# A change to a kernel

A Trainium2 kernel in raw Bass. Each change is traced through the code before it is run; then its result is given, and at the end why.

## The inputs

From the reference program:

~~~python
kernel_name = 'mk_recurrent_d2_jaxref_r8_b454f6'
~~~

The reference program's inputs, by name, type and shape:

~~~text
L0_attn_x: float32 [8, 1024, 128]
L0_attn_time_decay: float32 [128]
L0_attn_time_first: float32 [128]
L0_attn_time_shift: float32 [1, 1, 128]
L0_attn_Wk: float32 [128, 128]
L0_attn_Wv: float32 [128, 128]
L0_attn_Wr: float32 [128, 128]
L0_attn_Wck: float32 [512, 128]
L0_attn_Wcv: float32 [128, 512]
L0_attn_Wcr: float32 [128, 128]
L0_attn_ln1_w: float32 [128]
L0_attn_ln1_b: float32 [128]
L0_attn_ln2_w: float32 [128]
L0_attn_ln2_b: float32 [128]
L0_ffn_cn_w1: float32 [128, 128]
L0_ffn_cn_b1: float32 [128]
L0_ffn_cn_w2: float32 [128, 64]
L0_ffn_cn_b2: float32 [64]
L0_ffn_cn_w3: float32 [64, 32]
L0_ffn_cn_b3: float32 [32]
L0_ffn_cn_w4: float32 [32, 1]
L0_ffn_cn_b4: float32 [1]
L0_ffn_gc_w1: float32 [128, 64]
L0_ffn_gc_b1: float32 [64]
L0_ffn_gc_w2: float32 [64, 32]
L0_ffn_gc_b2: float32 [32]
L0_ffn_gc_w3: float32 [32, 1]
L0_ffn_gc_b3: float32 [1]
L0_ffn_adaptive_range: float32 [1]
L1_attn_wavelengths: float32 [128]
L1_attn_phase_bias: float32 [128]
L1_attn_Wq: float32 [128, 128]
L1_attn_bq: float32 [128]
L1_attn_Wk: float32 [128, 128]
L1_attn_bk: float32 [128]
L1_attn_Wv: float32 [128, 128]
L1_attn_bv: float32 [128]
L1_attn_Wo: float32 [128, 128]
L1_attn_bo: float32 [128]
L1_ffn_wqkv: float32 [2, 128, 1536]
L1_ffn_q_scale: float32 [2, 64]
L1_ffn_k_scale: float32 [2, 64]
L1_ffn_wo: float32 [2, 512, 128]
L1_ffn_ln_g: float32 [2, 128]
L1_ffn_ln_b: float32 [2, 128]
L1_ffn_w1: float32 [2, 128, 682]
L1_ffn_b1: float32 [2, 682]
L1_ffn_w2: float32 [2, 341, 128]
L1_ffn_b2: float32 [2, 128]
~~~

## The kernel

This version passes the check below. Parts that the changes do not touch are left out, as marked.

~~~python
from contextlib import ExitStack
import numpy as np
import concourse.bass as bass
from concourse import mybir
from concourse.alu_op_type import AluOpType as ALU
F32 = mybir.dt.float32
BF16 = mybir.dt.bfloat16
ACT = mybir.ActivationFunctionType
AX = mybir.AxisListType.X
B, T, D = 8, 1024, 128
P = 128
NT = T // P
HALF = 512
LAYERS = 2
HEADS, DH, WIN = 8, 64, 64
INNER = HEADS * DH
PAIRS = HEADS // 2
HID = int(D * 4 * 2 / 3)
CHUNKS = [(0, 128), (128, 128), (256, HID - 256)]
KEYS = P + WIN
EPS = 1e-5
QK_SCALE = 8.0
CYCLES = 3
FF = 4 * D
TWO_PI = 6.283185307179586
# ... lines 26 to 28 left out
ROUND = 12582912.0
PI_IN = float(np.nextafter(np.float32(np.pi), np.float32(0)))
FRONT = {}
# ... lines 32 to 38 left out
FRONT_COLS = _at
VEC = {n: i for i, n in enumerate(
    ["ln1_w", "ln1_b", "ln2_w", "ln2_b", "ts", "u", "cn_b1", "cn_b2", "cn_b3", "cn_b4",
     "gc_b1", "gc_b2", "gc_b3", "ar", "wave", "phase", "bq", "bk", "bv", "bo"])}
CST = {n: i for i, n in enumerate(["eps", "eps_sq", "tiny", "ln_1024", "half_pi"])}
DER = {n: i for i, n in enumerate(
    ["neg_ts", "one_plus_ts", "one_minus_ts", "half_gc_b3", "half_cn_b4", "ar7", "ar3",
     "inv_wave", "theta_q0", "theta_k0", "wave_eps", "half_u"])}
LVEC = {n: i for i, n in enumerate(
    ["qs", "qs_r", "ks", "ks_r", "ln_g", "ln_b", "b1a0", "b1a1", "b1a2", "b1g0", "b1g1", "b1g2", "b2"])}
C_ID, C_TW, C_PAIR, C_HEAD = slice(0, 128), slice(128, 256), slice(256, 384), slice(384, 386)
C_CST = 386
CONST_COLS = C_CST + len(CST)
WQK_COLS = 4 * PAIRS * P
LAYER_COLS = WQK_COLS + INNER + PAIRS * D
MLP_COLS = 2 * HID + len(CHUNKS) * D
class Signal:
    def __init__(self, ctx, nc, name, per, raised=0):
        self.sem = ctx.enter_context(nc.semaphore(name))
        self.per = per
        self.raised = raised
    def at(self, turn, n):
        return turn * self.per + n + self.raised
def build(nc, x_d, front_d, vec_d, layer_d, mlp_d, lvec_d, const_d, table_d, mask_d, out_d):
    ctx = ExitStack()
    with ctx:
        def sb(name, shape, dt=F32):
            return ctx.enter_context(nc.sbuf_tensor(name, shape, dt))
# ... lines 67 to 75 left out
        ident = const[:, C_ID]
# ... lines 77 to 81 left out
        def w(name, rows=P):
            return front[0:rows, FRONT[name]]
        def v(name, rows=P):
            return vec[0:rows, VEC[name]:VEC[name] + 1]
        def dv(name):
            return der[:, DER[name]:DER[name] + 1]
        def cst(name):
            return const[:, C_CST + CST[name]:C_CST + CST[name] + 1]
        def lv(name, rows=P):
            return lvec[0:rows, LVEC[name]:LVEC[name] + 1]
# ... lines 92 to 94 left out
        s_att = sb("s_att", [P, T])
# ... lines 96 to 112 left out
        aa = sb("aa", [P, T + 1])
        h_pad = sb("h_pad", [P, T + 1])
        def as_t(a):
            return a[:, 0:T].rearrange("p (n d) -> p n d", n=NT)
        xn_tt, hn_tt, y_tt = as_t(top), as_t(e_b), as_t(z_c)
        relus = [k_c, v_c, aa, top]
        work = sb("work", [P, 5 * T])
        at = [0]
        def cut(cols):
            at[0] += cols
            return work[:, at[0] - cols:at[0]]
        rot = cut(4 * T).rearrange("p (i k n) -> p i k n", i=2, k=4)
        rn_k = cut(T).rearrange("p (i n) -> p i n", i=2)
        out_tt, gate_c, o_tt = as_t(work[:, 0:T]), work[:, T:2 * T], as_t(work[:, 2 * T:3 * T])
        att_c = work[:, 3 * T:4 * T]
        at[0] = 0
        pt_win = cut(3 * HALF).rearrange("p (i e c k) -> p i e c k", i=3, e=2, c=2)
        mean_c = sb("mean_c", [P, 1])
        g1 = sb("g1", [P, 1])
# ... lines 132 to 138 left out
        ln_t = as_t(big)
        ln_c = big[:, T:2 * T]
        gelus = big[:, 2 * T:2 * T + 3 * HALF].rearrange("p (i n) -> p i n", i=3)
        ff = sb("ff", [P, PAIRS, T])
        v_win = sb("v_win", [P, NT, HEADS, DH])
        squares = ff[:, 0:2, :].rearrange("p i (k n) -> p i k n", k=2)
        v_att = sb("v_att", [P, NT, D + 1])
        p_win = sb("p_win", [P, 3, 2, 2 * P])
        h_s = sb("h_s", [P, T])
        rn_q = sb("rn_q", [P, PAIRS * NT * 2])
        top_s = sb("top_s", [P, 4, 2])
        neg_top = sb("neg_top", [P, 4, 2])
        den = sb("den", [P, 4, 2])
        rden = sb("rden", [P, 4, 2])
        rden_att = sb("rden_att", [P, NT])
        ps = ctx.enter_context(nc.psum_tensor("ps", [P, 8, HALF], F32))
        def both(n):
            return ps[:, n:n + 2, :]
        def flat(a):
            return a[:, :, :].rearrange("p (c n) d -> p c (n d)", c=2)
        def halves(a):
            return a.rearrange("p (c n) -> p c n", c=2)
        def sig(name, per=1, raised=0):
            return Signal(ctx, nc, name, per, raised)
# ... lines 163 to 190 left out
        y_in, x_mid_done = sig("y_in"), sig("x_mid_done")
# ... lines 192 to 196 left out
        pv_ps, pv_r, pv_sb = sig("pv_ps", NT), sig("pv_r", NT), sig("pv_sb", NT)
        at_ps, at_sb, ao_ps, ao_sb = sig("at_ps"), sig("at_sb"), sig("ao_ps"), sig("ao_sb")
        gate1, prod1, prod1_ps, out_done = sig("gate1"), sig("prod1", 2), sig("prod1_ps"), sig("out_done", raised=1)
        UNITS = 2 * len(CHUNKS)
        JOBS = PAIRS * 2
        STEPS = PAIRS * NT
        LAG = 3
        TAIL_SLOTS = 4 + UNITS
        shifted = sig("shifted", 2)
        qk4_ps, vw_ps, vw_sb = sig("qk4_ps", 4 * JOBS), sig("vw_ps", NT), sig("vw_sb", NT)
        sq_sb, norm_ps, norm_ln, norm_ex = sig("sq_sb", 2 * JOBS), sig("norm_ps", JOBS), sig("norm_ln", JOBS), sig("norm_ex", JOBS)
        qn_ln, qn_ex, qn_cl = sig("qn_ln", JOBS), sig("qn_ex"), sig("qn_cl")
        rotated, q_sum, k_sum, k_done = sig("rotated", 4 * JOBS), sig("q_sum", JOBS), sig("k_sum", JOBS), sig("k_done", JOBS)
        s_ps, s_top, s_neg, p_sb = sig("s_ps", STEPS), sig("s_top", STEPS), sig("s_neg", STEPS), sig("p_sb", STEPS)
        pt_ps = sig("pt_ps", STEPS)
# ... lines 212 to 214 left out
        wo_ps, y_mid = sig("wo_ps", raised=1), sig("y_mid")
# ... lines 216 to 219 left out
        down_ps, y_done = sig("down_ps"), sig("y_done", raised=1)
        block = ctx.enter_context(nc.Block())
        @block.sync
        def _(sp):
# ... lines 224 to 226 left out
            sp.dma_start(table[:, :, :], table_d).then_inc(w_in.sem, 16)
            sp.dma_start(work[:, 0:P + 2 * KEYS], mask_d).then_inc(w_in.sem, 16)
            def tokens(a, b):
                return a[b].rearrange("(n p) c -> p n c", p=P)
            def batch(b, more):
                if more:
                    sp.wait_ge(x_mid_done.sem, x_mid_done.at(b, 1))
                    sp.dma_start(x_in[:, :, :], tokens(x_d, b + 1)).then_inc(x_loaded.sem, 16)
                for l in range(LAYERS):
                    li = b * LAYERS + l
                    sp.wait_ge(wo_ps.sem, wo_ps.at(li, 0))
                    sp.dma_start(layer_w[:, :], layer_d[l]).then_inc(lw_loaded.sem, 16)
                    sp.wait_ge(y_done.sem, y_done.at(li, 0))
                    sp.dma_start(mlp_w[:, :], mlp_d[l]).then_inc(mlp_loaded.sem, 16)
                    sp.dma_start(lvec[:, :], lvec_d[l]).then_inc(mlp_loaded.sem, 16)
                sp.wait_ge(out_done.sem, out_done.at(b, 1))
                sp.dma_start(tokens(out_d, b), out_tt).then_inc(out_sent.sem, 16)
# ... lines 244 to 249 left out
        def _(pe):
            mm = nc.tensor.matmul
            def two(bank, lhsT, rhs, rows=P, start=True, stop=True):
                for c in range(2):
                    last = mm(ps[0:rows, bank + c, :], lhsT, rhs[:, c * HALF:(c + 1) * HALF], start=start, stop=stop)
                return last
            def turn8(bank, tiles):
                for i in range(NT):
                    last = nc.tensor.transpose(ps[:, bank + i // 4, (i % 4) * P:(i % 4 + 1) * P], tiles(i), ident)
                return last
# ... lines 260 to 278 left out
                two(6, w("wv"), z_c[:, :]).then_inc(v_ps.sem, 1)
# ... lines 280 to 372 left out
            def finish(bn):
                pe.wait_ge(prod1.sem, prod1.at(bn, 0))
                turn8(4, lambda i: s_att[:, i * P:(i + 1) * P]).then_inc(prod1_ps.sem, 1)
            def similarities(b, after):
                pe.wait_ge(trig.sem, trig.at(b, 4))
                for n in range(2 * NT):
                    c, kt = n // NT, n % NT
                    if n == 2:
                        pe.wait_ge(y_done.sem, y_done.at(b * LAYERS, 0))
                    if n == NT and after:
                        finish(b)
# ... lines 384 to 389 left out
            def middle_part(b, aside):
                pe.wait_ge(va_sb.sem, va_sb.at(b, 1))
                pe.wait_ge(out_done.sem, out_done.at(b, 0))
                for m in range(NT):
                    pe.wait_ge(sim_exp.sem, sim_exp.at(b, NT if m < NT // 2 else 2 * NT))
                    if m >= 2:
                        pe.wait_ge(pv_sb.sem, pv_sb.at(b, m - 1))
                    for kt in range(NT):
                        last = mm(ps[:, 4 + m % 2, 0:D + 1], p_att[:, kt, m * P:(m + 1) * P], v_att[:, kt, :],
                                  start=(kt == 0), stop=(kt == NT - 1))
                    last.then_inc(pv_ps.sem, 1)
                    next(aside, None)
                pe.wait_ge(pv_sb.sem, pv_sb.at(b, NT))
                turn8(0, lambda i: o_tt[:, i, :]).then_inc(at_ps.sem, 1)
                pe.wait_ge(at_sb.sem, at_sb.at(b, 1))
                two(2, w("ao"), att_c).then_inc(ao_ps.sem, 1)
            def layer_part(li, aside):
                wqk = layer_w[:, 0:WQK_COLS].rearrange("p (k h d) -> p k h d", k=4, h=PAIRS)
                wv = layer_w[:, WQK_COLS:WQK_COLS + INNER]
                wo = layer_w[:, WQK_COLS + INNER:].rearrange("p (h d) -> p h d", h=PAIRS)
                w1 = mlp_w[:, 0:2 * HID]
                w2 = mlp_w[:, 2 * HID:].rearrange("p (j d) -> p j d", j=len(CHUNKS))
                pe.wait_ge(lw_loaded.sem, lw_loaded.at(li, 16))
                pe.wait_ge(y_done.sem, y_done.at(li, 0))
                pe.wait_ge(shifted.sem, shifted.at(li, 2))
                for i in range(JOBS + 1):
                    hp, c = i // 2, i % 2
                    if i < JOBS:
                        cols = h_s[:, c * HALF:(c + 1) * HALF]
                        for kind in range(4):
                            if i and kind % 2:
                                pe.wait_ge(rotated.sem, rotated.at(li, 4 * (i - 1) + kind + 1))
                            elif i:
                                pe.wait_ge(sq_sb.sem, sq_sb.at(li, 2 * (i - 1) + kind // 2 + 1))
                            mm(ps[:, kind, :], wqk[:, kind, hp, :], cols, start=True, stop=True).then_inc(qk4_ps.sem, 1)
                        if i >= 2:
                            pe.wait_ge(qn_ln.sem, qn_ln.at(li, i - 1))
                        if i == 1:
                            pe.wait_ge(vw_sb.sem, vw_sb.at(li, 1))
                        mm(ps[:, 4, :], h_s[:, i * P:(i + 1) * P], wv, start=True, stop=True).then_inc(vw_ps.sem, 1)
                        next(aside, None)
                    if i:
                        pe.wait_ge(sq_sb.sem, sq_sb.at(li, 2 * i))
                        if i >= 2:
                            pe.wait_ge(norm_ln.sem, norm_ln.at(li, i - 1))
                        mm(ps[:, 5, :], pair_ones, squares[:, (i - 1) % 2, 1, :], start=True, stop=True)
                        pe.wait_ge(vw_sb.sem, vw_sb.at(li, min(i + 1, JOBS)))
                        if i == JOBS:
                            pe.wait_ge(qn_ln.sem, qn_ln.at(li, i - 1))
                        for t in range(4):
                            last = mm(ps[:, 4, 2 * t:2 * t + 2], squares[:, (i - 1) % 2, 0, t * P:(t + 1) * P], head_ones,
                                      start=True, stop=True)
                        last.then_inc(norm_ps.sem, 1)
                        next(aside, None)
                def scores(n):
                    hp, m = n // NT, n % NT
                    bank = 2 * (n % 2)
                    if n >= 2:
                        pe.wait_ge(p_sb.sem, p_sb.at(li, n - 1))
                    for e in range(2):
                        mm(ps[:, bank + e, 0:KEYS], ident16, first_mask if m == 0 else band_mask, start=True, stop=False)
                    for e in range(2):
                        rows = slice(e * DH, (e + 1) * DH)
                        last = mm(ps[:, bank + e, 0:KEYS], q_rot[rows, hp, m * P:(m + 1) * P],
                                  k_rot[rows, hp, m * P:m * P + KEYS], start=False, stop=True)
                    last.then_inc(s_ps.sem, 1)
                def turn_p(n):
                    m = n % NT
                    pe.wait_ge(p_norm.sem, p_norm.at(li, n + 1))
                    if n:
                        pe.wait_ge(pt_sb[(n - 1) % 2].sem, pt_sb[(n - 1) % 2].at(li, (n - 1) // 2 + 1))
                    for e in range(2):
                        for ch in range(2):
                            if m or ch:
                                last = nc.tensor.transpose(ps[:, 4, (2 * e + ch) * P:(2 * e + ch + 1) * P],
                                                           p_win[:, n % 3, e, ch * P:(ch + 1) * P], ident)
                    last.then_inc(pt_ps.sem, 1)
                def values(n):
                    hp, m = n // NT, n % NT
                    pe.wait_ge(pt_sb[n % 2].sem, pt_sb[n % 2].at(li, n // 2 + 1))
                    if n:
                        pe.wait_ge(o_sb.sem, o_sb.at(li, n))
                    for e in range(2):
                        for ch in range(2):
                            if m or ch:
                                last = mm(ps[e * DH:(e + 1) * DH, 5, 0:P], v_win[:, m - 1 + ch, 2 * hp + e, :],
                                          pt_win[:, n % 3, e, ch, :], start=(ch == 0 or m == 0), stop=(ch == 1))
                    last.then_inc(o_ps.sem, 1)
                pe.wait_ge(k_done.sem, k_done.at(li, JOBS))
                pe.wait_ge(q_sum.sem, q_sum.at(li, JOBS))
                pe.wait_ge(qn_ln.sem, qn_ln.at(li, JOBS))
                pe.wait_ge(norm_ln.sem, norm_ln.at(li, JOBS))
                for n in range(STEPS + LAG):
                    if n < STEPS:
                        scores(n)
                    if 2 <= n < STEPS + 2:
                        turn_p(n - 2)
                    if n >= LAG:
                        values(n - LAG)
                    if n % 2 == 0:
                        next(aside, None)
                pe.wait_ge(o_sb.sem, o_sb.at(li, STEPS))
                for c in range(2):
                    for hp in range(PAIRS):
                        last = mm(ps[:, c, :], wo[:, hp, :], ff[:, hp, c * HALF:(c + 1) * HALF],
                                  start=(hp == 0), stop=(hp == PAIRS - 1))
                last.then_inc(wo_ps.sem, 1)
                next(aside, None)
                pe.wait_ge(shifted2.sem, shifted2.at(li, 1))
                turn8(2, lambda i: h_s[:, i * P:(i + 1) * P]).then_inc(lnl_tp.sem, 1)
                next(aside, None)
                pe.wait_ge(lnl_t.sem, lnl_t.at(li, 1))
                turn8(4, lambda i: ln_t[:, i, :]).then_inc(lnl_ps.sem, 1)
                next(aside, None)
                pe.wait_ge(mlp_loaded.sem, mlp_loaded.at(li, 32))
                pe.wait_ge(lnl_c.sem, lnl_c.at(li, 1))
# ... lines 506 to 518 left out
                                  start=(j == 0), stop=(j == len(CHUNKS) - 1))
                last.then_inc(down_ps.sem, 1)
                next(aside, None)
            def batch(b, aside):
                middle_part(b, aside)
                for l in range(LAYERS):
                    layer_part(b * LAYERS + l, aside)
                for _ in aside:
                    pass
            for _ in block0(0):
                pass
            similarities(0, after=False)
            with pe.Fori(0, B - 1) as b:
# ... lines 532 to 536 left out
        def _(act):
            fn = nc.scalar.activation
            act.wait_ge(ready0.sem, 1)
            def rsqrt_of(k, turn, have, log, out):
                act.wait_ge(have.sem, have.at(turn, 1))
                fn(log_a[:, k, :], mv[:, k, :, 1], ACT.Ln, bias=cst("eps")).then_inc(log.sem, 1)
                act.wait_ge(log.sem, log.at(turn, 1))
                fn(rstd[:, k, :], log_a[:, k, :], ACT.Exp, scale=-0.5).then_inc(out.sem, 1)
            def block0(b):
                yield
                act.wait_ge(ln0_mv.sem, ln0_mv.at(b, 1))
                fn(log_a[:, 0, :], mv[:, 0, :, 1], ACT.Ln, bias=cst("eps")).then_inc(ln0_logs.sem, 1)
                fn(log_b[:, :], mv[:, 0, :, 1], ACT.Ln, bias=cst("eps_sq"), scale=1.0 + EPS).then_inc(ln0_logs.sem, 1)
                act.wait_ge(ln0_logs.sem, ln0_logs.at(b, 1))
                fn(rstd[:, 0, :], log_a[:, 0, :], ACT.Exp, scale=-0.5).then_inc(ln0_rstd.sem, 1)
# ... lines 552 to 655 left out
                fn(v_att[:, :, 0:D].rearrange("p (c n) d -> p c n d", c=2),
                   ps[:, 6:8, :].rearrange("p c (n d) -> p c n d", d=D), ACT.Copy).then_inc(va_sb.sem, 1)
                yield
                for n, (r, co) in enumerate([(k_c, e_a), (v_c, e_b)]):
                    act.wait_ge(reduced.sem, reduced.at(b, n + 1))
                    fn(co[:, :], r[:, :], ACT.Abs).then_inc(abs_s.sem, 1)
                    act.wait_ge(abs_s.sem, abs_s.at(b, n + 1))
                    fn(co[:, :], co[:, :], ACT.Sin, bias=cst("half_pi"), scale=-1.0).then_inc(trig.sem, 1)
                    fn(r[:, :], r[:, :], ACT.Sin).then_inc(trig.sem, 1)
                    yield
                    yield
            def finish(bn):
                act.wait_ge(y_done.sem, y_done.at(bn * LAYERS, 0))
                fn(gate_c, y[:, :], ACT.Tanh, scale=0.5).then_inc(gate1.sem, 1)
            def similarities(b, after):
                if after:
                    finish(b)
                for n in range(2 * NT):
                    c, kt = n // NT, n % NT
                    act.wait_ge(sim_ps.sem, sim_ps.at(b, n + 1))
                    fn(p_att[:, kt, c * HALF:(c + 1) * HALF], ps[:, (n + 2) % 4, :], ACT.Exp, scale=D ** -0.5).then_inc(sim_exp.sem, 1)
            def middle_part(b, aside):
                for m in range(NT):
                    next(aside, None)
                act.wait_ge(at_ps.sem, at_ps.at(b, 1))
                fn(halves(att_c), both(0), ACT.Identity, bias=v("bv")).then_inc(at_sb.sem, 1)
                act.wait_ge(ao_ps.sem, ao_ps.at(b, 1))
                fn(halves(s_att[:, :]), both(2), ACT.Identity, bias=v("bo")).then_inc(ao_sb.sem, 1)
            def layer_part(li, b, aside):
                act.wait_ge(y_in.sem, y_in.at(b, 1))
                act.wait_ge(y_done.sem, y_done.at(li, 0))
                fn(h_s[0:64, :], y[0:64, :], ACT.Copy).then_inc(shifted.sem, 1)
                fn(h_s[64:P, 1:T], y[64:P, 0:T - 1], ACT.Copy).then_inc(shifted.sem, 1)
                for i in range(JOBS + 1):
                    if i < JOBS:
                        if i >= 2:
                            act.wait_ge(norm_ps.sem, norm_ps.at(li, i - 1))
                        for kind in range(2):
                            act.wait_ge(rotated.sem, rotated.at(li, 4 * i + 2 * kind + 1))
                            fn(squares[:, i % 2, kind, :], ps[:, 2 * kind, :], ACT.Square).then_inc(sq_sb.sem, 1)
                        act.wait_ge(vw_ps.sem, vw_ps.at(li, i + 1))
                        fn(v_win[:, i, :, :], ps[:, 4, :].rearrange("p (h d) -> p h d", h=HEADS), ACT.Copy).then_inc(vw_sb.sem, 1)
                        next(aside, None)
                    if i:
                        act.wait_ge(norm_ps.sem, norm_ps.at(li, i))
                        if i >= 3:
                            act.wait_ge(k_done.sem, k_done.at(li, i - 2))
                        fn(rn_k[:, (i - 1) % 2, :], ps[:, 5, :], ACT.Ln, bias=cst("tiny"), scale=2.0 ** 20).then_inc(norm_ln.sem, 1)
                        fn(rn_q[:, 8 * (i - 1):8 * i], ps[:, 4, 0:8], ACT.Ln, bias=cst("tiny"), scale=2.0 ** 20).then_inc(qn_ln.sem, 1)
                        act.wait_ge(norm_ln.sem, norm_ln.at(li, i))
                        fn(rn_k[:, (i - 1) % 2, :], rn_k[:, (i - 1) % 2, :], ACT.Exp, bias=cst("ln_1024"), scale=-0.5).then_inc(norm_ex.sem, 1)
                        next(aside, None)
                act.wait_ge(qn_ln.sem, qn_ln.at(li, JOBS))
                fn(rn_q[:, :], rn_q[:, :], ACT.Exp, bias=cst("ln_1024"), scale=-0.5).then_inc(qn_ex.sem, 1)
                def exps(n):
                    hp, m = n // NT, n % NT
                    if n >= 3:
                        act.wait_ge(pt_ps.sem, pt_ps.at(li, n - 2))
                    act.wait_ge(s_neg.sem, s_neg.at(li, n + 1))
                    for e in range(2):
                        col = (hp * NT + m) * 2 + e
                        last = fn(p_win[:, n % 3, e, 2 * P - KEYS:], ps[:, 2 * (n % 2) + e, 0:KEYS], ACT.Exp,
                                  bias=neg_top[:, n % 4, e:e + 1], scale=rn_q[:, col:col + 1],
                                  accum_out=den[:, n % 4, e:e + 1])
                    last.then_inc(p_sb.sem, 1)
                def copy_pt(n):
                    act.wait_ge(pt_ps.sem, pt_ps.at(li, n + 1))
                    if n >= 3:
                        act.wait_ge(o_ps.sem, o_ps.at(li, n - 2))
                    lo = 0 if n % NT else 1
                    fn(pt_win[:, n % 3, :, lo:, :], ps[:, 4, :].rearrange("p (e c k) -> p e c k", e=2, c=2)[:, :, lo:, :],
                       ACT.Copy).then_inc(pt_sb[0].sem, 1)
                for n in range(STEPS + LAG):
                    if n < STEPS:
                        exps(n)
                    if 2 <= n < STEPS + 2 and n % 2 == 0:
                        copy_pt(n - 2)
                    if n % 2 == 0:
                        next(aside, None)
                next(aside, None)
                act.wait_ge(y_mid.sem, y_mid.at(li, 1))
                fn(h_s[0:64, :], y[0:64, :], ACT.Copy)
                fn(h_s[64:P, 1:T], y[64:P, 0:T - 1], ACT.Copy).then_inc(shifted2.sem, 1)
                next(aside, None)
                rsqrt_of(1, li, lnl_mv, lnl_log, lnl_rstd)
                act.wait_ge(mlp_loaded.sem, mlp_loaded.at(li, 32))
                act.wait_ge(lnl_ps.sem, lnl_ps.at(li, 1))
                fn(halves(ln_c), both(4), ACT.Identity, bias=lv("ln_b"), scale=lv("ln_g")).then_inc(lnl_c.sem, 1)
                next(aside, None)
                for u in range(UNITS):
                    n = CHUNKS[u // 2][1]
                    act.wait_ge(up_ps.sem, up_ps.at(li, u + 1))
                    if u >= 3:
                        act.wait_ge(up_sb.sem, up_sb.at(li, u - 2))
                    fn(gelus[0:n, u % 3, :], ps[0:n, 2 * (u % 3) + 1, :], ACT.Gelu, bias=lv(f"b1g{u // 2}", n)).then_inc(gelu_sb.sem, 1)
                    next(aside, None)
                next(aside, None)
            def batch(b, aside):
                middle_part(b, aside)
                for l in range(LAYERS):
                    layer_part(b * LAYERS + l, b, aside)
                for _ in aside:
                    pass
            for _ in block0(0):
                pass
            similarities(0, after=False)
            with act.Fori(0, B - 1) as b:
# ... lines 763 to 767 left out
        def _(dve):
# ... lines 769 to 771 left out
            for n, s in enumerate((out_sent, out_done, wo_ps, y_done)):
                nc.vector.memset(seed[:, n:n + 1], 0.0).then_inc(s.sem, 1)
            nc.vector.memset(v_att[:, :, D:D + 1], 1.0)
            nc.vector.memset(p_win[:, :, :, 0:2 * P - KEYS], 0.0).then_inc(setup.sem, 1)
            dve.wait_ge(w_in.sem, 16 * 5)
            nc.vector.tensor_copy(mask[:, :], work[:, 0:P + 2 * KEYS])
# ... lines 778 to 794 left out
            def moments(k, turn, src, have, done):
                for i in range(NT):
                    last = nc.vector.bn_stats(stats[:, k, i, :], src(i))
                last.then_inc(have.sem, 1)
                dve.wait_ge(have.sem, have.at(turn, 1))
                nc.vector.memset(carrier[:, k:k + 1], 0.0)
                for i in range(NT):
                    last = nc.vector.bn_aggr(mv[:, k, i, :], stats[:, k, i, :])
                last.then_inc(done.sem, 1)
            def normalise(k, dst, src):
                for i in range(NT):
                    last = ts_(dst[:, i, :], src(i), mv[:, k, i, 0:1], rstd[:, k, i:i + 1], ALU.subtract, ALU.mult)
                return last
            def bank_tile(bank):
                return lambda i: ps[:, bank + i // 4, (i % 4) * P:(i % 4 + 1) * P]
# ... lines 810 to 972 left out
            def finish(bn):
                dve.wait_ge(y_done.sem, y_done.at(bn * LAYERS, 0))
                dve.wait_ge(ao_sb.sem, ao_sb.at(bn, 0))
                tt(s_att[:, :], s_att[:, :], y[:, :], ALU.mult).then_inc(prod1.sem, 1)
                dve.wait_ge(prod1.sem, prod1.at(bn - 1, 1))
                dve.wait_ge(gate1.sem, gate1.at(bn, 0))
                stt(s_att[:, :], gate_c, 1.0, s_att[:, :], ALU.add, ALU.mult).then_inc(prod1.sem, 1)
                dve.wait_ge(prod1_ps.sem, prod1_ps.at(bn, 0))
                stt(flat(out_tt), both(4), 0.5, flat(x_mid), ALU.mult, ALU.add).then_inc(out_done.sem, 1)
            def similarities(b, after):
                if after:
                    finish(b)
                    dve.wait_ge(out_done.sem, out_done.at(b, 0))
                dve.wait_ge(y_c.sem, y_c.at(b, 1))
                nc.vector.tensor_copy(y[:, :], xn1[:, :]).then_inc(y_in.sem, 1)
                dve.wait_ge(x_new.sem, x_new.at(b, 1))
                nc.vector.tensor_copy(x_mid[:, :, :], x_in[:, :, :]).then_inc(x_mid_done.sem, 1)
            def middle_part(b, aside):
                for m in range(NT):
                    dve.wait_ge(pv_ps.sem, pv_ps.at(b, m + 1))
                    nc.vector.reciprocal(rden_att[:, m:m + 1], ps[:, 4 + m % 2, D:D + 1]).then_inc(pv_r.sem, 1)
                    dve.wait_ge(pv_r.sem, pv_r.at(b, m + 1))
                    ts_(o_tt[:, m, :], ps[:, 4 + m % 2, 0:D], rden_att[:, m:m + 1], None, ALU.mult).then_inc(pv_sb.sem, 1)
                    next(aside, None)
                dve.wait_ge(out_sent.sem, out_sent.at(b, 0))
            def layer_part(li, aside):
                dve.wait_ge(mlp_loaded.sem, mlp_loaded.at(li, 32))
                dve.wait_ge(qk4_ps.sem, qk4_ps.at(li, 1))
                nc.vector.memset(k_rot[:, :, 0:WIN], 0.0)
                for i in range(JOBS + 2):
                    if i >= 2:
                        hp, c, slot = (i - 2) // 2, i % 2, i % 2
                        dve.wait_ge(k_sum.sem, k_sum.at(li, i - 1))
                        dve.wait_ge(q_sum.sem, q_sum.at(li, i - 1))
                        dve.wait_ge(norm_ex.sem, norm_ex.at(li, i - 1))
                        stt(k_rot[:, hp, WIN + c * HALF:WIN + (c + 1) * HALF], rn_k[:, slot, :], 1e12, rot[:, slot, 2, :],
                            ALU.min, ALU.mult).then_inc(k_done.sem, 1)
                        dve.wait_ge(k_done.sem, k_done.at(li, i - 1))
                    if i < JOBS:
                        hp, c = i // 2, i % 2
                        for kind, scale in enumerate(("qs", "qs_r", "ks", "ks_r")):
                            dve.wait_ge(qk4_ps.sem, qk4_ps.at(li, 4 * i + kind + 1))
                            stt(rot[:, i % 2, kind, :], ps[:, kind, :], lv(scale), table[:, kind, c * HALF:(c + 1) * HALF],
                                ALU.mult, ALU.mult).then_inc(rotated.sem, 1)
                        next(aside, None)
                    if 1 <= i <= JOBS:
# ... lines 1019 to 1022 left out
                def tops(n):
                    hp, m = n // NT, n % NT
                    dve.wait_ge(s_ps.sem, s_ps.at(li, n + 1))
                    nc.vector.tensor_reduce(top_s[:, n % 4, :], ps[:, 2 * (n % 2):2 * (n % 2) + 2, 0:KEYS], axis=AX,
                                            op=ALU.max).then_inc(s_top.sem, 1)
                    dve.wait_ge(s_top.sem, s_top.at(li, n + 1))
                    col = (hp * NT + m) * 2
                    stt(neg_top[:, n % 4, :], top_s[:, n % 4, :], -1.0, rn_q[:, col:col + 2], ALU.mult, ALU.mult).then_inc(s_neg.sem, 1)
                def copy_pt(n):
                    dve.wait_ge(pt_ps.sem, pt_ps.at(li, n + 1))
                    if n >= 3:
                        dve.wait_ge(o_ps.sem, o_ps.at(li, n - 2))
                    nc.vector.tensor_copy(pt_win[:, n % 3, :, :, :],
                                          ps[:, 4, :].rearrange("p (e c k) -> p e c k", e=2, c=2)).then_inc(pt_sb[1].sem, 1)
                def sums_of_weights(n):
                    dve.wait_ge(p_sb.sem, p_sb.at(li, n + 1))
                    if n >= 4:
                        dve.wait_ge(p_norm.sem, p_norm.at(li, n - 3))
                    nc.vector.reciprocal(rden[:, n % 4, :], den[:, n % 4, :]).then_inc(p_den.sem, 1)
                def outputs(n):
                    hp, m = n // NT, n % NT
                    dve.wait_ge(o_ps.sem, o_ps.at(li, n + 1))
                    nc.vector.tensor_copy(ff[:, hp, m * P:(m + 1) * P], ps[:, 5, 0:P]).then_inc(o_sb.sem, 1)
                for n in range(STEPS + LAG):
                    if n < STEPS:
                        tops(n)
                    if 1 <= n <= STEPS:
                        sums_of_weights(n - 1)
                    if 2 <= n < STEPS + 2 and n % 2 == 1:
                        copy_pt(n - 2)
                    if n >= LAG:
                        outputs(n - LAG)
                    if n % 2 == 0:
                        next(aside, None)
                next(aside, None)
                dve.wait_ge(wo_ps.sem, wo_ps.at(li, 1))
                dve.wait_ge(shifted.sem, shifted.at(li, 2))
                tt(halves(y[:, :]), halves(y[:, :]), both(0), ALU.add).then_inc(y_mid.sem, 1)
                dve.wait_ge(lnl_tp.sem, lnl_tp.at(li, 1))
                moments(1, li, bank_tile(2), lnl_stats, lnl_mv)
                next(aside, None)
                dve.wait_ge(lnl_rstd.sem, lnl_rstd.at(li, 1))
                normalise(1, ln_t, bank_tile(2)).then_inc(lnl_t.sem, 1)
                next(aside, None)
                for u in range(UNITS):
                    j, c = u // 2, u % 2
                    n = CHUNKS[j][1]
                    dve.wait_ge(gelu_sb.sem, gelu_sb.at(li, u + 1))
                    stt(ff[0:n, j, c * HALF:(c + 1) * HALF], ps[0:n, 2 * (u % 3), :], lv(f"b1a{j}", n), gelus[0:n, u % 3, :],
                        ALU.add, ALU.mult).then_inc(up_sb.sem, 1)
                    next(aside, None)
                dve.wait_ge(down_ps.sem, down_ps.at(li, 1))
                stt(halves(y[:, :]), both(0), lv("b2"), halves(y[:, :]), ALU.add, ALU.add).then_inc(y_done.sem, 1)
                next(aside, None)
            def batch(b, aside):
                middle_part(b, aside)
                for l in range(LAYERS):
                    layer_part(b * LAYERS + l, aside)
                for _ in aside:
                    pass
# ... lines 1083 to 1091 left out
        def _(pool):
            add = nc.gpsimd.tensor_tensor
            def block0(b):
                for _ in range(71):
                    yield
                for j in range(4):
                    pool.wait_ge(kc_relu.sem, kc_relu.at(b, j + 1))
                    add(relus[j][:, 0:T], relus[j][:, 0:T], relus[j][:, 0:T], ALU.mult).then_inc(kc_sq.sem, 1)
                    yield
                    yield
            def layer_part(li, aside):
                for i in range(JOBS):
                    hp, c = i // 2, i % 2
                    pool.wait_ge(rotated.sem, rotated.at(li, 4 * i + 2))
                    add(q_rot[:, hp, c * HALF:(c + 1) * HALF], rot[:, i % 2, 0, :], rot[:, i % 2, 1, :], ALU.add).then_inc(q_sum.sem, 1)
                    pool.wait_ge(rotated.sem, rotated.at(li, 4 * i + 4))
                    add(rot[:, i % 2, 2, :], rot[:, i % 2, 2, :], rot[:, i % 2, 3, :], ALU.add).then_inc(k_sum.sem, 1)
                    next(aside, None)
                    next(aside, None)
                for n in range(STEPS + LAG):
                    if 1 <= n <= STEPS:
                        p = p_win[:, (n - 1) % 3, :, 2 * P - KEYS:]
                        pool.wait_ge(p_den.sem, p_den.at(li, n))
                        add(p, p, rden[:, (n - 1) % 4, :].rearrange("p (e u) -> p e u", u=1).broadcast_to((P, 2, KEYS)),
                            ALU.mult).then_inc(p_norm.sem, 1)
                    if n % 2 == 0:
                        next(aside, None)
                for _ in range(TAIL_SLOTS):
                    next(aside, None)
            def batch(b, aside):
                for m in range(NT):
                    next(aside, None)
                for l in range(LAYERS):
                    layer_part(b * LAYERS + l, aside)
                for _ in aside:
                    pass
# ... lines 1128 to 1132 left out
def _pad_rows(a, rows=P, cols=None):
    a = np.asarray(a, np.float32)
    if a.ndim == 1:
        return _pad_rows(a[:, None], rows)[:, 0]
    out = np.zeros((rows, cols or a.shape[1]), np.float32)
    out[:a.shape[0], :a.shape[1]] = a
    return out
def _column(a, repeat=False):
    a = np.asarray(a, np.float32).reshape(-1)
    return np.repeat(a, P) if repeat else _pad_rows(a)
def _by_chunk(a):
    a = _pad_rows(a, -(-a.shape[0] // P) * P)
    return a.reshape(-1, P, a.shape[1]).transpose(1, 0, 2).reshape(P, -1)
def _constants():
# ... lines 1147 to 1168 left out
    table = np.stack([np.tile(cos * scale, (4, 1)) * f(QK_SCALE), sign_rows(sin * scale) * f(QK_SCALE),
                      np.tile(cos / scale, (4, 1)), sign_rows(sin / scale)], axis=1).astype(f)
# ... lines 1171 to 1174 left out
def _layout(i):
    f = lambda n: np.asarray(i[n], np.float32)
    A, G, C, W = "L0_attn_", "L0_ffn_", "L1_attn_", "L1_ffn_"
# ... lines 1178 to 1196 left out
        two = lambda a: np.concatenate([a, a])
# ... lines 1198 to 1201 left out
def kernel(**inputs):
# ... lines 1203 to 1210 left out
    args = [nc.dram_tensor(n, a.shape, mybir.dt.from_np(a.dtype), kind="ExternalInput").ap() for n, a in arrays.items()]
    out = nc.dram_tensor("out", (B, T, D), F32, kind="ExternalOutput").ap()
# ... lines 1213 to 1216 left out
~~~

## The check

Each version is built for the chip and then run in the instruction-level simulator with its race detector on. The run must end, and the outputs must be finite and agree with the reference within bounds. A version can fail by a data race, a semaphore race, a deadlock, NaN or inf, wrong values, a read of memory that it has not written, or a refusal by the build. The simulator fills memory that was never written with NaN and refuses most reads of bytes that still belong to an earlier tile.

## Change 1, to the kernel above

~~~diff
--- before.py
+++ after.py
@@ -116,13 +116,12 @@
             return a[:, 0:T].rearrange("p (n d) -> p n d", n=NT)
         xn_tt, hn_tt, y_tt = as_t(top), as_t(e_b), as_t(z_c)
         relus = [k_c, v_c, aa, top]
-        work = sb("work", [P, 5 * T])
+        work = sb("work", [P, 4 * T])
         at = [0]
         def cut(cols):
             at[0] += cols
             return work[:, at[0] - cols:at[0]]
         rot = cut(4 * T).rearrange("p (i k n) -> p i k n", i=2, k=4)
-        rn_k = cut(T).rearrange("p (i n) -> p i n", i=2)
         out_tt, gate_c, o_tt = as_t(work[:, 0:T]), work[:, T:2 * T], as_t(work[:, 2 * T:3 * T])
         att_c = work[:, 3 * T:4 * T]
         at[0] = 0
@@ -142,8 +141,9 @@
         ff = sb("ff", [P, PAIRS, T])
         v_win = sb("v_win", [P, NT, HEADS, DH])
         squares = ff[:, 0:2, :].rearrange("p i (k n) -> p i k n", k=2)
+        rn_k = ff[:, 2, :].rearrange("p (i n) -> p i n", i=2)
         v_att = sb("v_att", [P, NT, D + 1])
-        p_win = sb("p_win", [P, 3, 2, 2 * P])
+        p_win = sb("p_win", [P, 4, 2, 2 * P])
         h_s = sb("h_s", [P, T])
         rn_q = sb("rn_q", [P, PAIRS * NT * 2])
         top_s = sb("top_s", [P, 4, 2])
@@ -200,9 +200,11 @@
         UNITS = 2 * len(CHUNKS)
         JOBS = PAIRS * 2
         STEPS = PAIRS * NT
-        LAG = 3
+        TURN = 3
+        LAG = TURN + 1
+        STEP_SLOTS = (0, 2, 4, 6, 7)
         TAIL_SLOTS = 4 + UNITS
-        shifted = sig("shifted", 2)
+        shifted, copied, copied2 = sig("shifted"), sig("copied"), sig("copied2")
         qk4_ps, vw_ps, vw_sb = sig("qk4_ps", 4 * JOBS), sig("vw_ps", NT), sig("vw_sb", NT)
         sq_sb, norm_ps, norm_ln, norm_ex = sig("sq_sb", 2 * JOBS), sig("norm_ps", JOBS), sig("norm_ln", JOBS), sig("norm_ex", JOBS)
         qn_ln, qn_ex, qn_cl = sig("qn_ln", JOBS), sig("qn_ex"), sig("qn_cl")
@@ -411,22 +413,24 @@
                 w2 = mlp_w[:, 2 * HID:].rearrange("p (j d) -> p j d", j=len(CHUNKS))
                 pe.wait_ge(lw_loaded.sem, lw_loaded.at(li, 16))
                 pe.wait_ge(y_done.sem, y_done.at(li, 0))
-                pe.wait_ge(shifted.sem, shifted.at(li, 2))
+                pe.wait_ge(shifted.sem, shifted.at(li, 1))
+                pe.wait_ge(copied.sem, copied.at(li, 1))
                 for i in range(JOBS + 1):
                     hp, c = i // 2, i % 2
                     if i < JOBS:
                         cols = h_s[:, c * HALF:(c + 1) * HALF]
                         for kind in range(4):
+                            if kind == 3:
+                                if i >= 2:
+                                    pe.wait_ge(qn_ln.sem, qn_ln.at(li, i - 1))
+                                if i == 1:
+                                    pe.wait_ge(vw_sb.sem, vw_sb.at(li, 1))
+                                mm(ps[:, 4, :], h_s[:, i * P:(i + 1) * P], wv, start=True, stop=True).then_inc(vw_ps.sem, 1)
                             if i and kind % 2:
                                 pe.wait_ge(rotated.sem, rotated.at(li, 4 * (i - 1) + kind + 1))
                             elif i:
                                 pe.wait_ge(sq_sb.sem, sq_sb.at(li, 2 * (i - 1) + kind // 2 + 1))
                             mm(ps[:, kind, :], wqk[:, kind, hp, :], cols, start=True, stop=True).then_inc(qk4_ps.sem, 1)
-                        if i >= 2:
-                            pe.wait_ge(qn_ln.sem, qn_ln.at(li, i - 1))
-                        if i == 1:
-                            pe.wait_ge(vw_sb.sem, vw_sb.at(li, 1))
-                        mm(ps[:, 4, :], h_s[:, i * P:(i + 1) * P], wv, start=True, stop=True).then_inc(vw_ps.sem, 1)
                         next(aside, None)
                     if i:
                         pe.wait_ge(sq_sb.sem, sq_sb.at(li, 2 * i))
@@ -444,6 +448,12 @@
                 def scores(n):
                     hp, m = n // NT, n % NT
                     bank = 2 * (n % 2)
+                    if m == 0:
+                        pe.wait_ge(k_done.sem, k_done.at(li, 2 * hp + 2))
+                        pe.wait_ge(q_sum.sem, q_sum.at(li, 2 * hp + 2))
+                    if n == 0:
+                        pe.wait_ge(sq_sb.sem, sq_sb.at(li, 2 * JOBS))
+                        pe.wait_ge(rotated.sem, rotated.at(li, 4 * JOBS))
                     if n >= 2:
                         pe.wait_ge(p_sb.sem, p_sb.at(li, n - 1))
                     for e in range(2):
@@ -455,6 +465,9 @@
                     last.then_inc(s_ps.sem, 1)
                 def turn_p(n):
                     m = n % NT
+                    if n == 0:
+                        pe.wait_ge(qn_ln.sem, qn_ln.at(li, JOBS))
+                        pe.wait_ge(norm_ln.sem, norm_ln.at(li, JOBS))
                     pe.wait_ge(p_norm.sem, p_norm.at(li, n + 1))
                     if n:
                         pe.wait_ge(pt_sb[(n - 1) % 2].sem, pt_sb[(n - 1) % 2].at(li, (n - 1) // 2 + 1))
@@ -462,7 +475,7 @@
                         for ch in range(2):
                             if m or ch:
                                 last = nc.tensor.transpose(ps[:, 4, (2 * e + ch) * P:(2 * e + ch + 1) * P],
-                                                           p_win[:, n % 3, e, ch * P:(ch + 1) * P], ident)
+                                                           p_win[:, n % 4, e, ch * P:(ch + 1) * P], ident)
                     last.then_inc(pt_ps.sem, 1)
                 def values(n):
                     hp, m = n // NT, n % NT
@@ -475,18 +488,14 @@
                                 last = mm(ps[e * DH:(e + 1) * DH, 5, 0:P], v_win[:, m - 1 + ch, 2 * hp + e, :],
                                           pt_win[:, n % 3, e, ch, :], start=(ch == 0 or m == 0), stop=(ch == 1))
                     last.then_inc(o_ps.sem, 1)
-                pe.wait_ge(k_done.sem, k_done.at(li, JOBS))
-                pe.wait_ge(q_sum.sem, q_sum.at(li, JOBS))
-                pe.wait_ge(qn_ln.sem, qn_ln.at(li, JOBS))
-                pe.wait_ge(norm_ln.sem, norm_ln.at(li, JOBS))
                 for n in range(STEPS + LAG):
                     if n < STEPS:
                         scores(n)
-                    if 2 <= n < STEPS + 2:
-                        turn_p(n - 2)
+                    if TURN <= n < STEPS + TURN:
+                        turn_p(n - TURN)
                     if n >= LAG:
                         values(n - LAG)
-                    if n % 2 == 0:
+                    if n % 8 in STEP_SLOTS:
                         next(aside, None)
                 pe.wait_ge(o_sb.sem, o_sb.at(li, STEPS))
                 for c in range(2):
@@ -496,6 +505,7 @@
                 last.then_inc(wo_ps.sem, 1)
                 next(aside, None)
                 pe.wait_ge(shifted2.sem, shifted2.at(li, 1))
+                pe.wait_ge(copied2.sem, copied2.at(li, 1))
                 turn8(2, lambda i: h_s[:, i * P:(i + 1) * P]).then_inc(lnl_tp.sem, 1)
                 next(aside, None)
                 pe.wait_ge(lnl_t.sem, lnl_t.at(li, 1))
@@ -674,18 +684,19 @@
                     c, kt = n // NT, n % NT
                     act.wait_ge(sim_ps.sem, sim_ps.at(b, n + 1))
                     fn(p_att[:, kt, c * HALF:(c + 1) * HALF], ps[:, (n + 2) % 4, :], ACT.Exp, scale=D ** -0.5).then_inc(sim_exp.sem, 1)
+            def shift(li, b):
+                act.wait_ge(y_in.sem, y_in.at(b, 1))
+                act.wait_ge(y_done.sem, y_done.at(li, 0))
+                fn(h_s[64:P, 1:T], y[64:P, 0:T - 1], ACT.Copy).then_inc(shifted.sem, 1)
             def middle_part(b, aside):
+                shift(b * LAYERS, b)
                 for m in range(NT):
                     next(aside, None)
                 act.wait_ge(at_ps.sem, at_ps.at(b, 1))
                 fn(halves(att_c), both(0), ACT.Identity, bias=v("bv")).then_inc(at_sb.sem, 1)
                 act.wait_ge(ao_ps.sem, ao_ps.at(b, 1))
                 fn(halves(s_att[:, :]), both(2), ACT.Identity, bias=v("bo")).then_inc(ao_sb.sem, 1)
-            def layer_part(li, b, aside):
-                act.wait_ge(y_in.sem, y_in.at(b, 1))
-                act.wait_ge(y_done.sem, y_done.at(li, 0))
-                fn(h_s[0:64, :], y[0:64, :], ACT.Copy).then_inc(shifted.sem, 1)
-                fn(h_s[64:P, 1:T], y[64:P, 0:T - 1], ACT.Copy).then_inc(shifted.sem, 1)
+            def layer_part(li, aside):
                 for i in range(JOBS + 1):
                     if i < JOBS:
                         if i >= 2:
@@ -709,12 +720,12 @@
                 fn(rn_q[:, :], rn_q[:, :], ACT.Exp, bias=cst("ln_1024"), scale=-0.5).then_inc(qn_ex.sem, 1)
                 def exps(n):
                     hp, m = n // NT, n % NT
-                    if n >= 3:
-                        act.wait_ge(pt_ps.sem, pt_ps.at(li, n - 2))
+                    if n >= 4:
+                        act.wait_ge(pt_ps.sem, pt_ps.at(li, n - 3))
                     act.wait_ge(s_neg.sem, s_neg.at(li, n + 1))
                     for e in range(2):
                         col = (hp * NT + m) * 2 + e
-                        last = fn(p_win[:, n % 3, e, 2 * P - KEYS:], ps[:, 2 * (n % 2) + e, 0:KEYS], ACT.Exp,
+                        last = fn(p_win[:, n % 4, e, 2 * P - KEYS:], ps[:, 2 * (n % 2) + e, 0:KEYS], ACT.Exp,
                                   bias=neg_top[:, n % 4, e:e + 1], scale=rn_q[:, col:col + 1],
                                   accum_out=den[:, n % 4, e:e + 1])
                     last.then_inc(p_sb.sem, 1)
@@ -728,13 +739,12 @@
                 for n in range(STEPS + LAG):
                     if n < STEPS:
                         exps(n)
-                    if 2 <= n < STEPS + 2 and n % 2 == 0:
-                        copy_pt(n - 2)
-                    if n % 2 == 0:
+                    if TURN <= n < STEPS + TURN and (n - TURN) % 2 == 0:
+                        copy_pt(n - TURN)
+                    if n % 8 in STEP_SLOTS:
                         next(aside, None)
                 next(aside, None)
                 act.wait_ge(y_mid.sem, y_mid.at(li, 1))
-                fn(h_s[0:64, :], y[0:64, :], ACT.Copy)
                 fn(h_s[64:P, 1:T], y[64:P, 0:T - 1], ACT.Copy).then_inc(shifted2.sem, 1)
                 next(aside, None)
                 rsqrt_of(1, li, lnl_mv, lnl_log, lnl_rstd)
@@ -753,7 +763,9 @@
             def batch(b, aside):
                 middle_part(b, aside)
                 for l in range(LAYERS):
-                    layer_part(b * LAYERS + l, b, aside)
+                    if l:
+                        shift(b * LAYERS + l, b)
+                    layer_part(b * LAYERS + l, aside)
                 for _ in aside:
                     pass
             for _ in block0(0):
@@ -985,6 +997,7 @@
                     dve.wait_ge(out_done.sem, out_done.at(b, 0))
                 dve.wait_ge(y_c.sem, y_c.at(b, 1))
                 nc.vector.tensor_copy(y[:, :], xn1[:, :]).then_inc(y_in.sem, 1)
+                dve.wait_ge(y_in.sem, y_in.at(b, 1))
                 dve.wait_ge(x_new.sem, x_new.at(b, 1))
                 nc.vector.tensor_copy(x_mid[:, :, :], x_in[:, :, :]).then_inc(x_mid_done.sem, 1)
             def middle_part(b, aside):
@@ -996,6 +1009,7 @@
                     next(aside, None)
                 dve.wait_ge(out_sent.sem, out_sent.at(b, 0))
             def layer_part(li, aside):
+                nc.vector.tensor_copy(h_s[0:64, :], y[0:64, :]).then_inc(copied.sem, 1)
                 dve.wait_ge(mlp_loaded.sem, mlp_loaded.at(li, 32))
                 dve.wait_ge(qk4_ps.sem, qk4_ps.at(li, 1))
                 nc.vector.memset(k_rot[:, :, 0:WIN], 0.0)
@@ -1048,16 +1062,17 @@
                         tops(n)
                     if 1 <= n <= STEPS:
                         sums_of_weights(n - 1)
-                    if 2 <= n < STEPS + 2 and n % 2 == 1:
-                        copy_pt(n - 2)
+                    if TURN <= n < STEPS + TURN and (n - TURN) % 2 == 1:
+                        copy_pt(n - TURN)
                     if n >= LAG:
                         outputs(n - LAG)
-                    if n % 2 == 0:
+                    if n % 8 in STEP_SLOTS:
                         next(aside, None)
                 next(aside, None)
                 dve.wait_ge(wo_ps.sem, wo_ps.at(li, 1))
-                dve.wait_ge(shifted.sem, shifted.at(li, 2))
                 tt(halves(y[:, :]), halves(y[:, :]), both(0), ALU.add).then_inc(y_mid.sem, 1)
+                dve.wait_ge(y_mid.sem, y_mid.at(li, 1))
+                nc.vector.tensor_copy(h_s[0:64, :], y[0:64, :]).then_inc(copied2.sem, 1)
                 dve.wait_ge(lnl_tp.sem, lnl_tp.at(li, 1))
                 moments(1, li, bank_tile(2), lnl_stats, lnl_mv)
                 next(aside, None)
@@ -1073,6 +1088,7 @@
                     next(aside, None)
                 dve.wait_ge(down_ps.sem, down_ps.at(li, 1))
                 stt(halves(y[:, :]), both(0), lv("b2"), halves(y[:, :]), ALU.add, ALU.add).then_inc(y_done.sem, 1)
+                dve.wait_ge(y_done.sem, y_done.at(li, 1))
                 next(aside, None)
             def batch(b, aside):
                 middle_part(b, aside)
@@ -1110,11 +1126,11 @@
                     next(aside, None)
                 for n in range(STEPS + LAG):
                     if 1 <= n <= STEPS:
-                        p = p_win[:, (n - 1) % 3, :, 2 * P - KEYS:]
+                        p = p_win[:, (n - 1) % 4, :, 2 * P - KEYS:]
                         pool.wait_ge(p_den.sem, p_den.at(li, n))
                         add(p, p, rden[:, (n - 1) % 4, :].rearrange("p (e u) -> p e u", u=1).broadcast_to((P, 2, KEYS)),
                             ALU.mult).then_inc(p_norm.sem, 1)
-                    if n % 2 == 0:
+                    if n % 8 in STEP_SLOTS:
                         next(aside, None)
                 for _ in range(TAIL_SLOTS):
                     next(aside, None)
~~~

### Trace

**Step 1. Hunks in order.**
- `work` shrinks from 5T to 4T columns. `rn_k` moves to `ff[:, 2, :]`. `p_win` gets 4 slots.
- `TURN = 3`, `LAG = 4`, `STEP_SLOTS`. `shifted` becomes per 1. `copied` and `copied2` are new.
- PE: waits on `shifted` 1 and `copied` 1. The V matmul (bank 4) moves before kind 3. The four waits before the step loop split into `scores` and `turn_p`, with `sq_sb` and `rotated` added. Transposes run at lag 3 and values at lag 4. A `copied2` wait is added.
- ACT: the upper-half copy moves into `shift`, called in `middle_part` for layer 0. The lower-half copies go. `exps` waits one transpose less.
- DVE: takes both lower-half copies, gains waits on `y_in`, `y_mid` and `y_done`, and loses its `shifted` wait.
- Pool: slot modulus 4 and the new slot rule.

**Step 2. Space and `work`.** `work` loses 4 KiB per partition and `p_win` gains 512 fp32, 2 KiB, so the total falls. `rot` is 2·4·512 = 4096 columns, exactly 4T; `att_c` ends at 4T; `pt_win` takes 1536 and the mask load 128+2·192 = 512. All fit.

**Step 3. Does `rn_k` in `ff[:, 2, :]` meet other users?** HID is 341, so the down projection reads `ff[0:85, 2, :]` in the preceding layer. ACT first writes `rn_k` at i = 1, after `shift` waited `y_done.at(li, 0)` = li+1. That follows `down_ps`, hence PE's reads. For layer 0 the shift is earlier in ACT's program, with the same wait. `outputs(16)` is the first DVE write to row block 2. DVE's reads of `rn_k` end with `dve.wait_ge(k_done.sem, k_done.at(li, i - 1))` at i = 9, value 8, so they are complete. Slot reuse keeps `k_done.at(li, i - 2)`. `squares` occupies blocks 0 and 1 only. No overlap remains.

**Step 4. V matmul moved.** At i = 0 no bank 4 wait is needed inside the layer. At i = 1 it waits `vw_sb` 1. At i = 5 it waits `qn_ln` 4, made by ACT's iteration 4 from `norm_ps` 4, which PE raised in its iteration 4; the V copy was covered by `vw_sb` min(5, 8) there. Can ACT be stuck behind this? ACT iteration 4 needs `rotated` 17 and 19, `vw_ps` 5 and `k_done` 2, all from PE iterations up to 4. ACT iteration 5 needs `rotated` 23 from kind 2, issued before V, then `vw_ps` 6. No cycle.

**Step 5. Removed PE barrier.** Removed together: `k_done` 8, `q_sum` 8, `qn_ln` 8, `norm_ln` 8.
- Banks 0 to 3: `scores(0)` waits `sq_sb` 16 and `rotated` 32, so every ACT square and DVE scaling has finished reading.
- Operands: n = 0 needs pair 0, both halves, counts 2 and 2; n = 8 waits 4; n = 24 waits 8. Keys `m * P:m * P + KEYS` reach column 1088 = WIN + T, inside one pair. The `k_rot` pad memset precedes the DVE instructions raising `k_done`, and DVE has waited on the first of those before its third iteration's later work; ACT and VectorE queues are strict FIFO by the Trainium skill's PSUM page, and the counted `k_done` operations come after it.
- Banks 4 and 5: `turn_p(0)` waits `qn_ln` 8 and `norm_ln` 8 before the transpose; `values(0)` comes later.

**Step 6. Does `pt_win` overwrite live `rot`?** `pt_win` covers work 0:1536, that is `rot[0, 0..2]`, last read for job 6 by Pool and DVE. `copy_pt(0)` needs `pt_ps` 1, from `turn_p(0)`, from `p_norm` 1, from `p_den` 1. DVE raises `p_den` only after its wait for `k_done` 8, and each `k_done` waited both `q_sum` and `k_sum`. Thus all sixteen Pool sums and all key products are complete. The barrier survives through this chain.

**Step 7. Step loop.** STEPS = 32, loop 0..35. `turn_p` runs n = 3..34, `values` 4..35.
- n = 4: `exps(4)` reuses `p_win` slot 0 and waits `pt_ps` 1 = `turn_p(0)`, issued at PE n = 3. `pt_ps` 1 also implies `p_den` 1, so `den[:, 0]` has been read.
- n = 10: PE `scores(10)` needs `p_sb` 9; `exps(8)` needs `pt_ps` 5, done at PE n = 7. `turn_p(7)` needs `p_norm` 8 and `copy_pt(6)` by ACT at n = 9. `values(6)` needs that copy and `o_sb` 6 from DVE n = 9. DVE n = 10 then awaits `turn_p(7)` and `values(6)`, both in PE n = 10.
- n = 35: `values(31)` waits the copy of 31, DVE at n = 34.

Parity matches: index 0 goes to ACT and `pt_sb[0]`. `pt_win` keeps three slots, guarded by `o_ps.at(li, n - 2)`. `top_s` and `neg_top` with modulus 4 are guarded by `p_sb.at(li, n - 1)` through `s_ps`. `rden` keeps `p_norm.at(li, n - 3)`. No deadlock.

**Step 8. Fourth `p_win` slot pad.** Columns 0:64 are read by the ch = 0 transpose. `nc.vector.memset(p_win[:, :, :, 0:2 * P - KEYS], 0.0)` covers all slots of the larger tensor, so slot 3 holds no NaN.

**Step 9. Copies into `h_s`.** ACT's early shift writes `h_s[64:P, 1:T]` while `middle_part` runs. Its last readers, `turn8(2, ...)` of the earlier layer, precede `down_ps` and `y_done`, which it awaits. It reads `y` after `y_in`. DVE's lower copy reads `y` after its own wait, `y_in` for layer 0 or `y_done` for layer 1; for layer 1 a wait or an explicit drain is necessary, because the VectorE page says its DRAIN does not make same-engine read-after-write safe. DVE had waited `lnl_tp` in the earlier layer, so `h_s[0:64]` is free. PE waits both halves.

The removed `shifted` wait guarded ACT's read of `y` against the `y_mid` write. DVE now waits `wo_ps`, raised by PE after PE's `shifted` wait, so the order holds. `copied2` reads after `y_mid` is awaited; PE waits `shifted2` and `copied2` before `turn8`, hence before `down_ps` and the next write to `y`. Operands start at partitions 0 and 64, one input each, and are legal.

**Step 10. Aside slots.** Formerly 18 step slots per layer; now 4·5+2 = 22 on PE, ACT, DVE and Pool alike. Per layer each engine has 16+22+10 = 48. Pool's 79 yields fit into 8+96. Each iteration's main dependencies reach only iterations up to the same one, so equal slot numbering adds no backward wait. `block0` is mostly left out; its buffers cannot be judged.

**Step 11. Weighing.** No certain fault emerged. The riskiest new access is `copy_pt(0)` over `rot` after the barrier's removal, closed by `dve.wait_ge(k_done.sem, k_done.at(li, i - 1))` ahead of `p_den`. The residue is unseen aside code whose slots shift, where a race would be the likeliest failure. The forecast is a pass.

Verdict before the run: it passes the check (chance of passing: 83 in 100).

### Result

The version failed with a data race.

~~~text
PsumBankConflict: PSUM bank conflict (core 0): Activation READ(ps) and the earlier PE WRITE(ps) both use PSUM bank 2, partitions 0-31, and nothing orders them: the earlier instruction is PE instruction #234 and engine Activation is only synchronized with PE instructions through #231.
Prior Instruction I-469 :  PE Matmult out=[dt.float32@ps_set+1024:[[4096, 128], [1, 512]]] in=[dt.float32@h_s_set:[[1024, 128], [1, 512]], dt.float32@layer_w_set+1024:[[3072, 128], [1, 128]]] start_tensor_calc=True stop_tensor_calc=True tile_size=(128, 128) tile_position=(0, 0)  update:S[qk4_ps]++1
Current Instruction I-4207 : ACT Activation wait:S[ao_ps]>=R[Activation_tmp_4180] out=[dt.float32@s_att_set:[[1024, 128], [1, 1024]]] in=[dt.float32@ps_set+1024:[[4096, 128], [1, 1024]], dt.float32@vec_set+19:[[20, 128], [1, 1]], 1, 0] func=ActivationFunctionType.Identity  update:S[ao_sb]++1
~~~

## Trying a fix

The message pairs PE #234 with ACT's `ao_sb` instruction on bank 2; ACT is synchronized only through PE #231. PE's write starts at `ps` column 1024, bank 1024/512 = 2: the kind 2 projection of job 0. ACT's read is `both(2)`, in `middle_part`. From #231, the second `ao` matmul, kinds 0, 1 and 2 are #232 to #234. Formerly PE waited for `shifted`, which ACT raised after that read. The change calls `shift(b * LAYERS, b)` at the head of ACT's `middle_part`, so `shifted` no longer covers it; `copied` comes from VectorE. Bank 3, kind 3, is equally exposed. PE must wait for `ao_sb` before kind 2. The end of its `middle_part` has `b` and runs once a batch; layer 1 is guarded by `y_done`.

~~~diff
--- before.py
+++ after.py
@@ -406,4 +406,5 @@
                 pe.wait_ge(at_sb.sem, at_sb.at(b, 1))
                 two(2, w("ao"), att_c).then_inc(ao_ps.sem, 1)
+                pe.wait_ge(ao_sb.sem, ao_sb.at(b, 1))
             def layer_part(li, aside):
                 wqk = layer_w[:, 0:WQK_COLS].rearrange("p (k h d) -> p k h d", k=4, h=PAIRS)
~~~

PE now starts layer 0 only after ACT has read banks 2 and 3, which restores the order that the late `shifted` gave, while the early shift stays. ACT's read waits only for `ao_ps`, already issued, so no cycle arises. `ao_sb` rises once a batch, so `ao_sb.at(b, 1)` is b + 1, and its next increment follows a later `ao_ps`. No space is added. What remains is a hidden fault in left-out aside code or in the longer step pipeline. Chance of passing: 84 in 100.

The patched version passed the check.

The run confirms that PE's wait on `ao_sb` removes the conflict and that no second fault shows; the patched version was not run on a chip. It cures the fault and keeps the early shift. It is placed wider than needed: kinds 0 and 1 of job 0 write banks 0 and 1 and can no longer overlap ACT's read. A wait before kind 2 of job 0 in layer 0 would keep that overlap; that placement was not run.

## Why change 1 failed

The rule that decides: a wait on a semaphore that an ACT compute instruction raises orders PE after all of ACT's earlier compute, not only after the instruction that raises it. In the passing kernel both `shifted` copies stood behind the `both(2)` read in ACT's program, so `shifted.at(li, 2)` protected the banks implicitly.

A run on a chip could go wrong too (not run): the Trainium skill's PSUM page says a PE write and a ScalarE read in one bank and quadrant at the same time raise `PSUM_COLLISION`, and that colliding reads mostly get wrong data. A `start=True` write that lands before the read would also overwrite the product.

The trace in hindsight. Step 9 went wrong. It examined moving the ACT copies only as accesses to `h_s` and `y`: "ACT's early shift writes `h_s[64:P, 1:T]` while `middle_part` runs." It assumed that `shifted` had told PE nothing else. Listing what stood before the old raise in ACT's program, and setting it beside PE's `mm(ps[:, kind, :], ...)` at i = 0, whose bank waits all need a nonzero `i`, would have exposed the banks.

Step 5 asked about banks 0 to 3 only at `scores(0)`, never at entry to the layer. Step 11 therefore sent the leftover risk to unseen aside code, although both conflicting lines are printed.

The slot counts 18 and 22 and the step-loop waits recount correctly. The 48 recounts on ACT and Pool; on PE and VectorE it rests partly on left-out lines. Step 4's claim on bank 4 at i = 0 holds for the failing version, where `pv_sb` covers that bank for layer 0 and `y_done` for layer 1; the patched version leaves both in place.

To carry over. When an instruction that raises a semaphore moves earlier on its engine, list every instruction that it moves past and that the waiter was also relying on, PSUM reads included, and find what still orders the waiter after each.
